# Software-pipelining the hi/lo split of CIN layers 1 and 2 on the Vector engine and TensorE, and moving chunk 0's layer-0 products to the Vector engine

A Trainium2 kernel in raw Bass, reviewed for correctness before it was run.

## The reference

~~~python
import numpy as np
import jax
import jax.numpy as jnp
def _softmax(x, axis=-1):
    return jax.nn.softmax(x, axis=axis)
def _gelu(x):
    return jax.nn.gelu(x, approximate=True)
def _silu(x):
    return jax.nn.silu(x)
def _sigmoid(x):
    return jax.nn.sigmoid(x)
def _layernorm(x, axis=-1, eps=1e-05):
    m = jnp.mean(x, axis=axis, keepdims=True)
    v = jnp.var(x, axis=axis, keepdims=True)
    return (x - m) / jnp.sqrt(v + eps)
def _scatter_add(tgt, idx, src, axis=0):
    return tgt.at[idx].add(src)
def _segment_sum(src, seg, n):
    return jax.ops.segment_sum(src, seg, n)
kernel_name = 'mk_dlrm_tower_d1_rec_r8_fc60b7'
def setup_inputs(seed: int=0):
    np.random.seed(seed)
    _w = jnp.asarray
    def _rec_inputs():
        import jax
        import jax.numpy as jnp
        _tk = jax.random.key(seed)
        dense_ctx = jax.random.normal(jax.random.fold_in(_tk, 190), (512, 16), jnp.float32)
        ids = jnp.stack([jax.random.randint(jax.random.fold_in(_tk, 200 + f), (512,), 0, v, jnp.int32) for f, v in enumerate([1250, 1000, 1250, 125000, 1250, 1000, 12500, 1000, 12500, 1000, 1250, 1250, 1000, 1000, 125000, 1250, 1250, 1000, 1250, 1250, 1000, 1250, 12500, 125000, 125000, 1250, 1000, 1000, 125000, 125000, 1000, 12500, 125000, 12500, 1250, 1000, 12500, 125000, 12500])], axis=1)
        tbl_0 = 0.05 * jax.random.normal(jax.random.fold_in(_tk, 500 + 0), (1250, 16), jnp.float32)
        tbl_1 = 0.05 * jax.random.normal(jax.random.fold_in(_tk, 500 + 1), (1000, 16), jnp.float32)
        tbl_2 = 0.05 * jax.random.normal(jax.random.fold_in(_tk, 500 + 2), (1250, 16), jnp.float32)
        tbl_3 = 0.05 * jax.random.normal(jax.random.fold_in(_tk, 500 + 3), (125000, 16), jnp.float32)
        tbl_4 = 0.05 * jax.random.normal(jax.random.fold_in(_tk, 500 + 4), (1250, 16), jnp.float32)
        tbl_5 = 0.05 * jax.random.normal(jax.random.fold_in(_tk, 500 + 5), (1000, 16), jnp.float32)
        tbl_6 = 0.05 * jax.random.normal(jax.random.fold_in(_tk, 500 + 6), (12500, 16), jnp.float32)
        tbl_7 = 0.05 * jax.random.normal(jax.random.fold_in(_tk, 500 + 7), (1000, 16), jnp.float32)
        tbl_8 = 0.05 * jax.random.normal(jax.random.fold_in(_tk, 500 + 8), (12500, 16), jnp.float32)
        tbl_9 = 0.05 * jax.random.normal(jax.random.fold_in(_tk, 500 + 9), (1000, 16), jnp.float32)
        tbl_10 = 0.05 * jax.random.normal(jax.random.fold_in(_tk, 500 + 10), (1250, 16), jnp.float32)
        tbl_11 = 0.05 * jax.random.normal(jax.random.fold_in(_tk, 500 + 11), (1250, 16), jnp.float32)
        tbl_12 = 0.05 * jax.random.normal(jax.random.fold_in(_tk, 500 + 12), (1000, 16), jnp.float32)
        tbl_13 = 0.05 * jax.random.normal(jax.random.fold_in(_tk, 500 + 13), (1000, 16), jnp.float32)
        tbl_14 = 0.05 * jax.random.normal(jax.random.fold_in(_tk, 500 + 14), (125000, 16), jnp.float32)
        tbl_15 = 0.05 * jax.random.normal(jax.random.fold_in(_tk, 500 + 15), (1250, 16), jnp.float32)
        tbl_16 = 0.05 * jax.random.normal(jax.random.fold_in(_tk, 500 + 16), (1250, 16), jnp.float32)
        tbl_17 = 0.05 * jax.random.normal(jax.random.fold_in(_tk, 500 + 17), (1000, 16), jnp.float32)
        tbl_18 = 0.05 * jax.random.normal(jax.random.fold_in(_tk, 500 + 18), (1250, 16), jnp.float32)
        tbl_19 = 0.05 * jax.random.normal(jax.random.fold_in(_tk, 500 + 19), (1250, 16), jnp.float32)
        tbl_20 = 0.05 * jax.random.normal(jax.random.fold_in(_tk, 500 + 20), (1000, 16), jnp.float32)
        tbl_21 = 0.05 * jax.random.normal(jax.random.fold_in(_tk, 500 + 21), (1250, 16), jnp.float32)
        tbl_22 = 0.05 * jax.random.normal(jax.random.fold_in(_tk, 500 + 22), (12500, 16), jnp.float32)
        tbl_23 = 0.05 * jax.random.normal(jax.random.fold_in(_tk, 500 + 23), (125000, 16), jnp.float32)
        tbl_24 = 0.05 * jax.random.normal(jax.random.fold_in(_tk, 500 + 24), (125000, 16), jnp.float32)
        tbl_25 = 0.05 * jax.random.normal(jax.random.fold_in(_tk, 500 + 25), (1250, 16), jnp.float32)
        tbl_26 = 0.05 * jax.random.normal(jax.random.fold_in(_tk, 500 + 26), (1000, 16), jnp.float32)
        tbl_27 = 0.05 * jax.random.normal(jax.random.fold_in(_tk, 500 + 27), (1000, 16), jnp.float32)
        tbl_28 = 0.05 * jax.random.normal(jax.random.fold_in(_tk, 500 + 28), (125000, 16), jnp.float32)
        tbl_29 = 0.05 * jax.random.normal(jax.random.fold_in(_tk, 500 + 29), (125000, 16), jnp.float32)
        tbl_30 = 0.05 * jax.random.normal(jax.random.fold_in(_tk, 500 + 30), (1000, 16), jnp.float32)
        tbl_31 = 0.05 * jax.random.normal(jax.random.fold_in(_tk, 500 + 31), (12500, 16), jnp.float32)
        tbl_32 = 0.05 * jax.random.normal(jax.random.fold_in(_tk, 500 + 32), (125000, 16), jnp.float32)
        tbl_33 = 0.05 * jax.random.normal(jax.random.fold_in(_tk, 500 + 33), (12500, 16), jnp.float32)
        tbl_34 = 0.05 * jax.random.normal(jax.random.fold_in(_tk, 500 + 34), (1250, 16), jnp.float32)
        tbl_35 = 0.05 * jax.random.normal(jax.random.fold_in(_tk, 500 + 35), (1000, 16), jnp.float32)
        tbl_36 = 0.05 * jax.random.normal(jax.random.fold_in(_tk, 500 + 36), (12500, 16), jnp.float32)
        tbl_37 = 0.05 * jax.random.normal(jax.random.fold_in(_tk, 500 + 37), (125000, 16), jnp.float32)
        tbl_38 = 0.05 * jax.random.normal(jax.random.fold_in(_tk, 500 + 38), (12500, 16), jnp.float32)
        _rk = jax.random.fold_in(_tk, 7)
        W_top1 = 0.0606339 * jax.random.normal(jax.random.fold_in(_tk, 801), (272, 512), jnp.float32)
        W_top2 = 0.0441942 * jax.random.normal(jax.random.fold_in(_tk, 802), (512, 256), jnp.float32)
        W_top3 = 0.0625 * jax.random.normal(jax.random.fold_in(_tk, 803), (256, 1), jnp.float32)
        b_top1 = jnp.zeros((512,), jnp.float32)
        b_top2 = jnp.zeros((256,), jnp.float32)
        return (dense_ctx, ids, tbl_0, tbl_1, tbl_2, tbl_3, tbl_4, tbl_5, tbl_6, tbl_7, tbl_8, tbl_9, tbl_10, tbl_11, tbl_12, tbl_13, tbl_14, tbl_15, tbl_16, tbl_17, tbl_18, tbl_19, tbl_20, tbl_21, tbl_22, tbl_23, tbl_24, tbl_25, tbl_26, tbl_27, tbl_28, tbl_29, tbl_30, tbl_31, tbl_32, tbl_33, tbl_34, tbl_35, tbl_36, tbl_37, tbl_38, W_top1, b_top1, W_top2, b_top2, W_top3)
    dense_ctx, ids, tbl_0, tbl_1, tbl_2, tbl_3, tbl_4, tbl_5, tbl_6, tbl_7, tbl_8, tbl_9, tbl_10, tbl_11, tbl_12, tbl_13, tbl_14, tbl_15, tbl_16, tbl_17, tbl_18, tbl_19, tbl_20, tbl_21, tbl_22, tbl_23, tbl_24, tbl_25, tbl_26, tbl_27, tbl_28, tbl_29, tbl_30, tbl_31, tbl_32, tbl_33, tbl_34, tbl_35, tbl_36, tbl_37, tbl_38, W_top1, b_top1, W_top2, b_top2, W_top3 = _rec_inputs()
    def _L0_rec_setup():
        import jax, jax.numpy as jnp
        import numpy as np
        B, F, D = (1024, 39, 16)
        HIDDEN = [128, 128, 128]
        def _cin(x, Ws, bs):
            F0 = x.shape[1]
            h = x
            outs = []
            n = len(Ws)
            for i, (W, b) in enumerate(zip(Ws, bs)):
                L = W.shape[-1]
                Fk = h.shape[1]
                Wr = W.reshape(F0, Fk, L)
                z = jnp.einsum('bfd,bgd->bfgd', x, h)
                cur = jax.nn.relu(jnp.einsum('bfgd,fgl->bld', z, Wr) + b[None, :, None])
                if i != n - 1:
                    h = cur[:, :L // 2]
                    direct = cur[:, L // 2:]
                else:
                    direct = cur
                outs.append(direct)
            return jnp.concatenate(outs, axis=1).sum(-1)
        key = jax.random.key(seed)
        ks = jax.random.split(key, 8)
        x = jax.random.normal(ks[0], (B, F, D), dtype=jnp.float32)
        field_nums = [F]
        Ws, bs = ([], [])
        for i, L in enumerate(HIDDEN):
            fan_in = field_nums[0] * field_nums[-1]
            lim = np.sqrt(6.0 / fan_in)
            Ws.append(jax.random.uniform(ks[1 + i], (fan_in, L), jnp.float32, -lim, lim))
            bs.append(jnp.zeros((L,), jnp.float32))
            field_nums.append(L // 2)
        return {'x': x, 'W0': Ws[0], 'W1': Ws[1], 'W2': Ws[2], 'b0': bs[0], 'b1': bs[1], 'b2': bs[2]}
    _L0_rec_all = _L0_rec_setup()
    _L0_rec_in = {k: v for k, v in _L0_rec_all.items() if k in ('W0', 'W1', 'W2', 'b0', 'b1', 'b2')}
    del _L0_rec_all
    return {'dense_ctx': dense_ctx, 'ids': ids, 'tbl_0': tbl_0, 'tbl_1': tbl_1, 'tbl_2': tbl_2, 'tbl_3': tbl_3, 'tbl_4': tbl_4, 'tbl_5': tbl_5, 'tbl_6': tbl_6, 'tbl_7': tbl_7, 'tbl_8': tbl_8, 'tbl_9': tbl_9, 'tbl_10': tbl_10, 'tbl_11': tbl_11, 'tbl_12': tbl_12, 'tbl_13': tbl_13, 'tbl_14': tbl_14, 'tbl_15': tbl_15, 'tbl_16': tbl_16, 'tbl_17': tbl_17, 'tbl_18': tbl_18, 'tbl_19': tbl_19, 'tbl_20': tbl_20, 'tbl_21': tbl_21, 'tbl_22': tbl_22, 'tbl_23': tbl_23, 'tbl_24': tbl_24, 'tbl_25': tbl_25, 'tbl_26': tbl_26, 'tbl_27': tbl_27, 'tbl_28': tbl_28, 'tbl_29': tbl_29, 'tbl_30': tbl_30, 'tbl_31': tbl_31, 'tbl_32': tbl_32, 'tbl_33': tbl_33, 'tbl_34': tbl_34, 'tbl_35': tbl_35, 'tbl_36': tbl_36, 'tbl_37': tbl_37, 'tbl_38': tbl_38, 'W_top1': W_top1, 'b_top1': b_top1, 'W_top2': W_top2, 'b_top2': b_top2, 'W_top3': W_top3, 'L0_rec_W0': _L0_rec_in['W0'], 'L0_rec_W1': _L0_rec_in['W1'], 'L0_rec_W2': _L0_rec_in['W2'], 'L0_rec_b0': _L0_rec_in['b0'], 'L0_rec_b1': _L0_rec_in['b1'], 'L0_rec_b2': _L0_rec_in['b2']}
def reference(dense_ctx, ids, tbl_0, tbl_1, tbl_2, tbl_3, tbl_4, tbl_5, tbl_6, tbl_7, tbl_8, tbl_9, tbl_10, tbl_11, tbl_12, tbl_13, tbl_14, tbl_15, tbl_16, tbl_17, tbl_18, tbl_19, tbl_20, tbl_21, tbl_22, tbl_23, tbl_24, tbl_25, tbl_26, tbl_27, tbl_28, tbl_29, tbl_30, tbl_31, tbl_32, tbl_33, tbl_34, tbl_35, tbl_36, tbl_37, tbl_38, W_top1, b_top1, W_top2, b_top2, W_top3, L0_rec_W0, L0_rec_W1, L0_rec_W2, L0_rec_b0, L0_rec_b1, L0_rec_b2):
    import jax
    import jax.numpy as jnp
    def _L0_rec_ref(x, W0, W1, W2, b0, b1, b2):
        import jax, jax.numpy as jnp
        import numpy as np
        B, F, D = (1024, 39, 16)
        HIDDEN = [128, 128, 128]
        def _cin(x, Ws, bs):
            F0 = x.shape[1]
            h = x
            outs = []
            n = len(Ws)
            for i, (W, b) in enumerate(zip(Ws, bs)):
                L = W.shape[-1]
                Fk = h.shape[1]
                Wr = W.reshape(F0, Fk, L)
                z = jnp.einsum('bfd,bgd->bfgd', x, h)
                cur = jax.nn.relu(jnp.einsum('bfgd,fgl->bld', z, Wr) + b[None, :, None])
                if i != n - 1:
                    h = cur[:, :L // 2]
                    direct = cur[:, L // 2:]
                else:
                    direct = cur
                outs.append(direct)
            return jnp.concatenate(outs, axis=1).sum(-1)
        return _cin(x, [W0, W1, W2], [b0, b1, b2])
    e = jnp.stack([tbl_0[ids[:, 0]], tbl_1[ids[:, 1]], tbl_2[ids[:, 2]], tbl_3[ids[:, 3]], tbl_4[ids[:, 4]], tbl_5[ids[:, 5]], tbl_6[ids[:, 6]], tbl_7[ids[:, 7]], tbl_8[ids[:, 8]], tbl_9[ids[:, 9]], tbl_10[ids[:, 10]], tbl_11[ids[:, 11]], tbl_12[ids[:, 12]], tbl_13[ids[:, 13]], tbl_14[ids[:, 14]], tbl_15[ids[:, 15]], tbl_16[ids[:, 16]], tbl_17[ids[:, 17]], tbl_18[ids[:, 18]], tbl_19[ids[:, 19]], tbl_20[ids[:, 20]], tbl_21[ids[:, 21]], tbl_22[ids[:, 22]], tbl_23[ids[:, 23]], tbl_24[ids[:, 24]], tbl_25[ids[:, 25]], tbl_26[ids[:, 26]], tbl_27[ids[:, 27]], tbl_28[ids[:, 28]], tbl_29[ids[:, 29]], tbl_30[ids[:, 30]], tbl_31[ids[:, 31]], tbl_32[ids[:, 32]], tbl_33[ids[:, 33]], tbl_34[ids[:, 34]], tbl_35[ids[:, 35]], tbl_36[ids[:, 36]], tbl_37[ids[:, 37]], tbl_38[ids[:, 38]]], axis=1)
    z = _L0_rec_ref(e, L0_rec_W0, L0_rec_W1, L0_rec_W2, L0_rec_b0, L0_rec_b1, L0_rec_b2)
    z = z.reshape(z.shape[0], -1)
    h = jnp.concatenate([z, dense_ctx], axis=1)
    h = jnp.maximum(h @ W_top1 + b_top1, 0.0)
    h = jnp.maximum(h @ W_top2 + b_top2, 0.0)
    y = h @ W_top3
    return y
_drawn_inputs = setup_inputs
def setup_inputs(seed=0):
    import zlib
    import numpy as np
    out = dict(_drawn_inputs(seed))
    spreads = {'b_top1': (0.0, 2.0),
     'b_top2': (0.0, 2.0),
     'L0_rec_b0': (0.0, 0.331),
     'L0_rec_b1': (0.0, 0.487),
     'L0_rec_b2': (0.0, 0.8)}
    factors = {'tbl_0': 8.0,
     'tbl_1': 8.0,
     'tbl_2': 8.0,
     'tbl_3': 8.0,
     'tbl_4': 8.0,
     'tbl_5': 8.0,
     'tbl_6': 8.0,
     'tbl_7': 8.0,
     'tbl_8': 8.0,
     'tbl_9': 8.0,
     'tbl_10': 8.0,
     'tbl_11': 8.0,
     'tbl_12': 8.0,
     'tbl_13': 8.0,
     'tbl_14': 8.0,
     'tbl_15': 8.0,
     'tbl_16': 8.0,
     'tbl_17': 8.0,
     'tbl_18': 8.0,
     'tbl_19': 8.0,
     'tbl_20': 8.0,
     'tbl_21': 8.0,
     'tbl_22': 8.0,
     'tbl_23': 8.0,
     'tbl_24': 8.0,
     'tbl_25': 8.0,
     'tbl_26': 8.0,
     'tbl_27': 8.0,
     'tbl_28': 8.0,
     'tbl_29': 8.0,
     'tbl_30': 8.0,
     'tbl_31': 8.0,
     'tbl_32': 8.0,
     'tbl_33': 8.0,
     'tbl_34': 8.0,
     'tbl_35': 8.0,
     'tbl_36': 8.0,
     'tbl_37': 8.0,
     'tbl_38': 8.0,
     'L0_rec_W0': 8.0,
     'L0_rec_W1': 5.653,
     'L0_rec_W2': 4.807,
     'dense_ctx': 8.0}
    for name, (base, spread) in spreads.items():
        noise = np.random.default_rng([zlib.crc32(name.encode()), seed]).standard_normal(out[name].shape)
        drawn = base * np.exp(spread * noise) if base else spread * noise
        out[name] = jnp.asarray(drawn.astype(out[name].dtype))
    for name, factor in factors.items():
        out[name] = (out[name] * factor).astype(out[name].dtype)
    return out
~~~

## The kernel before

This version passed the check below.

~~~python
from contextlib import ExitStack
from itertools import cycle
import concourse.bass as bass
import concourse.mybir as mybir
F32 = mybir.dt.float32
F32R = mybir.dt.float32r
I32 = mybir.dt.int32
ALU = mybir.AluOpType
ACT = mybir.ActivationFunctionType
AX_X = mybir.AxisListType.X
P = 128
F = 39
D = 16
B = 512
CB = 32
CN = CB * D
CHUNKS = B // CB
PAIRS = CHUNKS // 2
HALF = 64
L = 128
OFFS = 20
J0 = 3
R0 = J0 * F
T0 = -(-OFFS // J0)
R0_LAST = (OFFS - J0 * (T0 - 1)) * F
T1 = -(-F // 2)
G = 4
H = 2
NG1 = -(-T1 // G)
K0 = -(-T0 // H)
XROWS = 60
NG = 10
GF = P // CB
DOUBLE = 2
C_RING = 4
HL_RING = 2
HL0_RING = K0
TOP = 512
TOP2 = 256
DENSE = 16
def build(nc, table, ids, bases, w0a, w0b, w1s, w1f, w2s, w2f, biases, denseT, wt1, bt1, wt2, bt2, wt3, out):
    ctx = ExitStack()
    with ctx:
        def sb(name, shape, dt=F32):
            return ctx.enter_context(nc.sbuf_tensor(name, shape, dt))
        def bank(name):
            return ctx.enter_context(nc.psum_tensor(name, [P, CN], F32))
        def sem(name):
            return ctx.enter_context(nc.semaphore(name))
        xT = [nc.dram_tensor(f"xT{q}", [XROWS, CN], F32, kind="Internal") for q in range(2)]
        ids_sb = sb("ids_sb", [P, CHUNKS * NG], I32)
        bases_sb = sb("bases_sb", [P, NG], I32)
        rows_sb = sb("rows_sb", [P, 2, NG], I32)
        emb = sb("emb", [P, 2, NG, D])
        xa = sb("xa", [R0, CN])
        xb = sb("xb", [R0, T0, CN])
        xrep = sb("xrep", [P, NG1 + DOUBLE, G, CN])
        zf = sb("zf", [P, C_RING, H, CN])
        hl = sb("hl", [P, HL_RING, 2, H, CN], F32R)
        z0 = sb("z0", [R0, 2, H, CN])
        hl0 = sb("hl0", [R0, HL0_RING, 2, H, CN], F32R)
        w0_sb = sb("w0_sb", [R0, 2, T0, L], F32R)
        w1_sb = sb("w1_sb", [P, 2, NG1, H, L], F32R)
        w2_sb = sb("w2_sb", [P, 2, NG1, H, L], F32R)
        w1f_sb = sb("w1f_sb", [P, NG1, H, L])
        w2f_sb = sb("w2f_sb", [P, NG1, H, L])
        bias_sb = sb("bias_sb", [P, 3])
        direct01 = sb("direct01", [P, 2, CN])
        direct2 = sb("direct2", [P, CN])
        sums01 = sb("sums01", [P, B])
        sums2 = sb("sums2", [P, B])
        dense_sb = sb("dense_sb", [DENSE, B])
        wt1_sb = sb("wt1_sb", [P, 2, TOP])
        wt1d_sb = sb("wt1d_sb", [DENSE, TOP])
        wt2_sb = sb("wt2_sb", [P, TOP // P, TOP2])
        wt3_sb = sb("wt3_sb", [P, TOP2 // P])
        bt1_sb = sb("bt1_sb", [P, TOP // P])
        bt2_sb = sb("bt2_sb", [P, TOP2 // P])
        w0_in0 = z0[:, 0].rearrange("p h n -> p (h n)")[:, 0:T0 * L]
        w0_in1 = z0[:, 1].rearrange("p h n -> p (h n)")[:, 0:T0 * L]
        zf_flat = zf[:].rearrange("p r h n -> p (r h n)")
        NW = NG1 * H * L
        w1_in_sb = zf_flat[:, 0:NW]
        w2_in_sb = zf_flat[:, NW:2 * NW]
        top1 = zf_flat[:, 0:TOP // P * B].rearrange("p (m b) -> p m b", b=B)
        top2 = zf_flat[:, TOP // P * B:(TOP + TOP2) // P * B].rearrange("p (m b) -> p m b", b=B)
        y_sb = zf_flat[0:1, (TOP + TOP2) // P * B:((TOP + TOP2) // P + 1) * B]
        acc = [bank("acc0"), bank("acc1")]
        h1 = bank("h1")
        h2 = bank("h2")
        zs = ctx.enter_context(nc.psum_tensor("zs", [P, 2, H, CN], F32))
        ids_in = sem("ids_in")
        small_in = sem("small_in")
        w0_in = sem("w0_in")
        w12_in = sem("w12_in")
        top_in = sem("top_in")
        w_step = sem("w_step")
        rows_ready = sem("rows_ready")
        gathers_begun = sem("gathers_begun")
        copies_begun = sem("copies_begun")
        gathered = [sem(f"gathered{q}") for q in range(2)]
        xT_written = [sem(f"xT_written{q}") for q in range(2)]
        x0_loaded = sem("x0_loaded")
        xrep_loaded = [sem(f"xrep_loaded{g}") for g in range(NG1 + DOUBLE)]
        zf_made = sem("zf_made")
        zf_free = sem("zf_free")
        zs_made = sem("zs_made")
        hi_made = sem("hi_made")
        lo_made = sem("lo_made")
        hl_free = sem("hl_free")
        z0_made = sem("z0_made")
        hi0_made = sem("hi0_made")
        lo0_made = sem("lo0_made")
        hl0_free = sem("hl0_free")
        h1_ready = sem("h1_ready")
        h2_ready = sem("h2_ready")
        direct01_ready = sem("direct01_ready")
        direct2_ready = sem("direct2_ready")
        sums01_done = sem("sums01_done")
        sums2_done = sem("sums2_done")
        top_done = sem("top_done")
        top_relu = sem("top_relu")
        y_done = sem("y_done")
        y_out = sem("y_out")
        block = ctx.enter_context(nc.Block())
        def group(layer, c, g):
            return c * (2 * NG1) + ((layer - 1) * NG1 + g)
        def over_pairs(eng, pair):
            pair(0, True, False)
            with eng.Fori(1, PAIRS - 1) as i:
                pair(i, False, False)
            pair(PAIRS - 1, False, True)
        def known(c, *values):
            return isinstance(c, int) and c in values
        def xrep_slot(q, g):
            return q * DOUBLE + g if g < DOUBLE else g + DOUBLE
        def tiles0(k):
            return min(H, T0 - H * k)
        @block.sync
        def _(sp):
            sp.dma_start(ids_sb[:], ids).then_inc(ids_in, 16)
            sp.dma_start(bases_sb[:], bases).then_inc(ids_in, 16)
            sp.dma_start(bias_sb[:], biases).then_inc(small_in, 16)
            sp.dma_start(w0_in0, w0a.rearrange("p t l -> p (t l)")).then_inc(w0_in, 16)
            sp.dma_start(w0_in1, w0b.rearrange("p t l -> p (t l)")).then_inc(w0_in, 16)
            sp.dma_start(w1_in_sb, w1s).then_inc(w12_in, 16)
            sp.dma_start(w2_in_sb, w2s).then_inc(w12_in, 16)
            def transpose_x(i, q):
                sp.wait_ge(gathered[q], (i + 1) * (NG * 16))
                sp.sem_inc(copies_begun, 1)
                if not known(i, 0):
                    sp.wait_ge(x0_loaded, (i * 2 + q - 1) * (2 * J0 * 16))
                    sp.sem_inc(copies_begun, 1)
                    for g in range(NG1):
                        sp.wait_ge(xrep_loaded[xrep_slot(q, g)], (i if g < DOUBLE else i * 2 + q - 1) * 32)
                        sp.sem_inc(copies_begun, 1)
                for row0, rows in ((0, F), (F, XROWS - F)):
                    for a in range(GF):
                        n = (rows - 1 - a) // GF + 1
                        dst = bass.AP(tensor=xT[q], offset=(row0 + a) * CN,
                                      ap=[[D, CB], [GF * CN, n], [1, D]])
                        sp.dma_start(dst, emb[a * CB:(a + 1) * CB, q, 0:n, :]).then_inc(xT_written[q], 16)
                sp.wait_ge(xT_written[q], (i + 1) * (2 * GF * 16))
                sp.sem_inc(copies_begun, 1)
            def load_x0(i, q):
                c = i * 2 + q
                if not known(c, 0):
                    sp.wait_ge(z0_made, c * K0)
                for j in range(J0):
                    rows = slice(j * F, (j + 1) * F)
                    sp.dma_start(xa[rows, :], xT[q].ap()[0:F, :]).then_inc(x0_loaded, 16)
                    window = bass.AP(tensor=xT[q], offset=j * CN, ap=[[CN, F], [J0 * CN, T0], [1, CN]])
                    sp.dma_start(xb[rows, :, :], window).then_inc(x0_loaded, 16)
            def load_xrep(i, q, groups):
                c = i * 2 + q
                for g in groups:
                    back = 2 if g < DOUBLE else 1
                    if not (isinstance(c, int) and c < back):
                        sp.wait_ge(zf_made, group(2, c - back, g + 1))
                    for a in range(2):
                        src = bass.AP(tensor=xT[q], offset=(2 * G * g + a) * CN,
                                      ap=[[0, HALF], [2 * CN, G], [1, CN]])
                        slot = xrep_slot(q, g)
                        sp.dma_start(xrep[a * HALF:(a + 1) * HALF, slot, :, :], src).then_inc(xrep_loaded[slot], 16)
            early, late = range(DOUBLE), range(DOUBLE, NG1)
            transpose_x(0, 0)
            load_x0(0, 0)
            load_xrep(0, 0, range(NG1))
            sp.dma_start(w1f_sb[:].rearrange("p g h l -> p (g h l)"), w1f).then_inc(w12_in, 16)
            sp.dma_start(w2f_sb[:].rearrange("p g h l -> p (g h l)"), w2f).then_inc(w12_in, 16)
            transpose_x(0, 1)
            load_x0(0, 1)
            sp.dma_start(dense_sb[:], denseT).then_inc(top_in, 16)
            sp.dma_start(wt1_sb[0:HALF, 0, :], wt1[HALF:P, :]).then_inc(top_in, 16)
            sp.dma_start(wt1_sb[HALF:P, 0, :], wt1[0:HALF, :]).then_inc(top_in, 16)
            sp.dma_start(wt1_sb[:, 1, :], wt1[P:2 * P, :]).then_inc(top_in, 16)
            sp.dma_start(wt1d_sb[:], wt1[2 * P:, :]).then_inc(top_in, 16)
            sp.dma_start(wt2_sb[:], wt2.rearrange("(k p) n -> p k n", p=P)).then_inc(top_in, 16)
            sp.dma_start(wt3_sb[:], wt3).then_inc(top_in, 16)
            sp.dma_start(bt1_sb[:], bt1).then_inc(top_in, 16)
            sp.dma_start(bt2_sb[:], bt2).then_inc(top_in, 16)
            def pair(i, first, last):
                for q in range(2):
                    if last and q == 1:
                        break
                    i1, q1 = (i, 1) if q == 0 else (i + 1, 0)
                    load_xrep(i1, q1, early)
                    if not last:
                        transpose_x(i + 1, q)
                        load_x0(i + 1, q)
                    load_xrep(i1, q1, late)
            over_pairs(sp, pair)
            sp.wait_ge(y_done, 1)
            sp.dma_start(out.rearrange("b o -> o b"), y_sb).then_inc(y_out, 16)
            sp.wait_ge(y_out, 16)
        @block.gpsimd
        def _(pool):
            def gather(i, q):
                if not known(i, 0):
                    pool.wait_ge(xT_written[q], i * (2 * GF * 16))
                pool.tensor_tensor(rows_sb[:, q, :], ids_sb[:, bass.ds((i * 2 + q) * NG, NG)],
                                   bases_sb[:], ALU.add).then_inc(rows_ready, 1)
                pool.wait_ge(rows_ready, i * 2 + (q + 1))
                pool.sem_inc(gathers_begun, 1)
                for g in range(NG):
                    n = min(P, (F - GF * g) * CB)
                    pool.indirect_dma_start(
                        out=emb[0:n, q, g, :], out_offset=None, in_=table,
                        in_offset=bass.IndirectOffsetOnAxis(ap=rows_sb[0:n, q, g:g + 1], axis=0),
                    ).then_inc(gathered[q], 16)
            def layer0(i, q):
                c = i * 2 + q
                def product(k):
                    n, at = tiles0(k), c * K0 + k
                    if not (isinstance(at, int) and at < 2):
                        pool.wait_ge(lo0_made, at - 1)
                    pool.tensor_tensor(z0[:, k % 2, 0:n, :], xb[:, H * k:H * k + n, :],
                                       xa[:].unsqueeze(1).to_broadcast([R0, n, CN]),
                                       ALU.mult).then_inc(z0_made, 1)
                def rest(k):
                    n = tiles0(k)
                    pool.wait_ge(hi0_made, c * K0 + (k + 1))
                    pool.tensor_tensor(hl0[:, k, 1, 0:n, :], z0[:, k % 2, 0:n, :],
                                       hl0[:, k, 0, 0:n, :].bitcast(F32),
                                       ALU.subtract).then_inc(lo0_made, 1)
                pool.wait_ge(x0_loaded, (c + 1) * (2 * J0 * 16))
                for k in range(K0):
                    product(k)
                    if k:
                        rest(k - 1)
                rest(K0 - 1)
            pool.wait_ge(ids_in, 32)
            gather(0, 0)
            gather(0, 1)
            pool.wait_ge(w_step, 3)
            def pair(i, first, last):
                for q in range(2):
                    layer0(i, q)
                    if not last:
                        gather(i + 1, q)
            over_pairs(pool, pair)
        @block.vector
        def _(dve):
            h_of = {1: h1, 2: h2}
            def products(dst, layer, c, q, g, half, made):
                in0 = xrep[:, xrep_slot(q, g), half * H:(half + 1) * H, :]
                dve.tensor_tensor(dst, in0, h_of[layer][:].unsqueeze(1).to_broadcast([P, H, CN]),
                                  ALU.mult).then_inc(made, 1)
            def group_products(layer, c, q, g):
                at = group(layer, c, g)
                if not (isinstance(at, int) and at < 2):
                    dve.wait_ge(lo_made, at - 1)
                products(zs[:, g_of[0] % 2], layer, c, q, g, 0, zs_made)
                dve.wait_ge(zf_free, at + 1)
                products(zf[:, g_of[0] % C_RING], layer, c, q, g, 1, zf_made)
                slot = g_of[0] % HL_RING
                dve.wait_ge(hi_made, at + 1)
                dve.tensor_tensor(hl[:, slot, 1], zs[:, g_of[0] % 2], hl[:, slot, 0].bitcast(F32),
                                  ALU.subtract).then_inc(lo_made, 1)
                g_of[0] += 1
            def sum_over_d(sums, direct, c, done):
                dve.tensor_reduce(sums[:, bass.ds(c * CB, CB)],
                                  direct.rearrange("p (b d) -> p b d", d=D), AX_X,
                                  ALU.add).then_inc(done, 1)
            def layer2_sums(c):
                dve.wait_ge(direct2_ready, c + 1)
                sum_over_d(sums2, direct2[:], c, sums2_done)
            def split_weights(dst, src, step):
                hi, lo = dst
                dve.tensor_copy(hi, src).then_inc(w_step, 1)
                dve.wait_ge(w_step, step + 1)
                dve.tensor_tensor(lo, src, hi.bitcast(F32), ALU.subtract).then_inc(w_step, 1)
            dve.wait_ge(w0_in, 32)
            dve.tensor_tensor(w0_in0, w0_in0, w0_in1, ALU.add).then_inc(w_step, 1)
            dve.wait_ge(w_step, 1)
            flat0 = [w0_sb[:, s].rearrange("p t l -> p (t l)") for s in range(2)]
            split_weights(flat0, w0_in0, 1)
            dve.wait_ge(w12_in, 64)
            for n, (w, src) in enumerate(((w1_sb, w1_in_sb), (w2_sb, w2_in_sb))):
                split_weights([w[:, s].rearrange("p g h l -> p (g h l)") for s in range(2)], src, 3 + 2 * n)
            dve.wait_ge(w_step, 7)
            g_of = [0]
            def pair(i, first, last):
                for q in range(2):
                    c = i * 2 + q
                    dve.wait_ge(h1_ready, (c + 1) * 2)
                    for g in range(NG1):
                        dve.wait_ge(xrep_loaded[xrep_slot(q, g)], (i + 1 if g < DOUBLE else c + 1) * 32)
                        group_products(1, c, q, g)
                    if not (first and q == 0):
                        layer2_sums(c - 1)
                    dve.wait_ge(h2_ready, (c + 1) * 2)
                    for g in range(NG1):
                        group_products(2, c, q, g)
                        if g == 1:
                            dve.wait_ge(direct01_ready, (c + 1) * 2)
                            sum_over_d(sums01, direct01[:, q], c, sums01_done)
            over_pairs(dve, pair)
            layer2_sums(CHUNKS - 1)
        @block.tensor
        def _(pe):
            pe.sem_inc(zf_free, C_RING)
            pe.sem_inc(hl_free, HL_RING)
            pe.sem_inc(hl0_free, HL0_RING)
            banks = cycle(acc)
            g_of = [0]
            def layer0(c, bank_read):
                bank = next(banks)
                if bank_read is not None:
                    pe.wait_ge(*bank_read)
                for k in range(K0):
                    n = tiles0(k)
                    pe.wait_ge(hi0_made, c * K0 + (k + 1))
                    for part_w, part_z in ((1, 0), (0, 0), (0, 1)):
                        if part_z:
                            pe.wait_ge(lo0_made, c * K0 + (k + 1))
                        for u in range(n):
                            t = H * k + u
                            rows = R0_LAST if t == T0 - 1 else R0
                            mm = pe.matmul(bank[:], w0_sb[0:rows, part_w, t, :], hl0[0:rows, k, part_z, u, :],
                                           start=(t == 0 and part_w == 1),
                                           stop=(t == T0 - 1 and part_z == 1))
                    mm.then_inc(hl0_free, 1)
            def layer12(layer, c, bank_read):
                w, wf = ((w1_sb, w1f_sb), (w2_sb, w2f_sb))[layer - 1]
                bank = next(banks)
                pe.wait_ge(*bank_read)
                for g in range(NG1):
                    at = group(layer, c, g)
                    pe.wait_ge(zf_made, at + 1)
                    for u in range(H):
                        rows = HALF if g == NG1 - 1 and u == H - 1 else P
                        mm = pe.matmul(bank[:], wf[0:rows, g, u, :], zf[0:rows, g_of[0] % C_RING, u, :],
                                       start=(g == 0 and u == 0), stop=False)
                    mm.then_inc(zf_free, 1)
                    pe.wait_ge(hi_made, at + 1)
                    slot = g_of[0] % HL_RING
                    for part_w, part_z in ((1, 0), (0, 0), (0, 1)):
                        if part_z:
                            pe.wait_ge(lo_made, at + 1)
                        for u in range(H):
                            mm = pe.matmul(bank[:], w[:, part_w, g, u, :], hl[:, slot, part_z, u, :],
                                           start=False, stop=(g == NG1 - 1 and u == H - 1 and part_z == 1))
                    mm.then_inc(hl_free, 1)
                    g_of[0] += 1
            pe.wait_ge(w_step, 7)
            layer0(0, None)
            def pair(i, first, last):
                for q in range(2):
                    c = i * 2 + q
                    end = last and q == 1
                    layer12(1, c, (w12_in, 64) if first and q == 0 else (direct01_ready, c * 2 + 1))
                    if not end:
                        layer0(c + 1, (direct01_ready, 1) if first and q == 0 else (direct2_ready, c))
                    layer12(2, c, (direct2_ready, c) if end else (direct01_ready, c * 2 + 2))
            over_pairs(pe, pair)
            pe.wait_ge(top_in, 9 * 16)
            pe.wait_ge(sums01_done, CHUNKS)
            pe.wait_ge(sums2_done, CHUNKS)
            for m in range(TOP // P):
                cols = slice(m * P, (m + 1) * P)
                pe.matmul(zs[:, m // 2, m % 2, :], wt1_sb[:, 0, cols], sums01[:], start=True, stop=False)
                pe.matmul(zs[:, m // 2, m % 2, :], wt1_sb[:, 1, cols], sums2[:], start=False, stop=False)
                pe.matmul(zs[:, m // 2, m % 2, :], wt1d_sb[:, cols], dense_sb[:], start=False,
                          stop=True).then_inc(top_done, 1)
            pe.wait_ge(direct2_ready, CHUNKS)
            for k in range(TOP // P):
                pe.wait_ge(top_relu, k + 1)
                for m in range(TOP2 // P):
                    mm = pe.matmul(acc[m][:], wt2_sb[:, k, m * P:(m + 1) * P], top1[:, k, :],
                                   start=(k == 0), stop=(k == TOP // P - 1))
                    if k == TOP // P - 1:
                        mm.then_inc(top_done, 1)
            for k in range(TOP2 // P):
                pe.wait_ge(top_relu, TOP // P + k + 1)
                mm = pe.matmul(zs[0:1, 0, 0, :], wt3_sb[:, k:k + 1], top2[:, k, :],
                               start=(k == 0), stop=(k == TOP2 // P - 1))
            mm.then_inc(top_done, 1)
        @block.scalar
        def _(act):
            lo, hi = slice(0, HALF), slice(HALF, P)
            banks = cycle(acc)
            g_of = [0]
            def relu(dst, src, rows, layer):
                return act.activation(dst, src, ACT.Relu, bias=bias_sb[rows, layer:layer + 1])
            def split0(c, k):
                n = tiles0(k)
                act.wait_ge(hl0_free, c * K0 + (k + 1))
                act.wait_ge(z0_made, c * K0 + (k + 1))
                act.copy(hl0[:, k, 0, 0:n, :], z0[:, k % 2, 0:n, :]).then_inc(hi0_made, 1)
            def split12(layer, c, g):
                at = group(layer, c, g)
                act.wait_ge(hl_free, at + 1)
                act.wait_ge(zs_made, at + 1)
                act.copy(hl[:, g_of[0] % HL_RING, 0], zs[:, g_of[0] % 2]).then_inc(hi_made, 1)
                g_of[0] += 1
            def layer0(c, q):
                bank = next(banks)
                act.wait_ge(hl0_free, HL0_RING + (c + 1) * K0)
                if not known(c, 0):
                    act.wait_ge(zf_made, group(1, c - 1, NG1))
                relu(h1[lo, :], bank[lo, :], lo, 0).then_inc(h1_ready, 1)
                relu(h1[hi, :], bank[lo, :], lo, 0).then_inc(h1_ready, 1)
                if not known(c, 0, 1):
                    act.wait_ge(sums01_done, c - 1)
                relu(direct01[hi, q, :], bank[hi, :], hi, 0).then_inc(direct01_ready, 1)
            def layer1(c, q):
                bank = next(banks)
                act.wait_ge(hl_free, group(1, c, NG1) + HL_RING)
                if not known(c, 0):
                    act.wait_ge(zf_made, group(2, c - 1, NG1))
                relu(h2[lo, :], bank[lo, :], lo, 1).then_inc(h2_ready, 1)
                relu(h2[hi, :], bank[lo, :], lo, 1).then_inc(h2_ready, 1)
                relu(direct01[lo, q, :], bank[hi, :], hi, 1).then_inc(direct01_ready, 1)
            def layer2(c, bank):
                act.wait_ge(hl_free, group(2, c, NG1) + HL_RING)
                if not known(c, 0):
                    act.wait_ge(sums2_done, c)
                relu(direct2[:], bank[:], slice(0, P), 2).then_inc(direct2_ready, 1)
            act.wait_ge(small_in, 16)
            for k in range(K0):
                split0(0, k)
            layer0(0, 0)
            split0(1, 0)
            split0(1, 1)
            layer2_bank = [None]
            def pair(i, first, last):
                for q in range(2):
                    c = i * 2 + q
                    end = last and q == 1
                    for g in range(NG1):
                        split12(1, c, g)
                        if g in (1, 3) and not end:
                            split0(c + 1, 2 + g // 2)
                        if g == 3 and not (first and q == 0):
                            layer2(c - 1, layer2_bank[0])
                    layer1(c, q)
                    for g in range(NG1):
                        split12(2, c, g)
                        if g == 2 and not end:
                            layer0(c + 1, 1 - q)
                        if g in (2, 4) and not last:
                            split0(c + 2, g // 2 - 1)
                    layer2_bank[0] = next(banks)
            over_pairs(act, pair)
            layer2(CHUNKS - 1, layer2_bank[0])
            act.wait_ge(top_in, 9 * 16)
            for m in range(TOP // P):
                act.wait_ge(top_done, m + 1)
                act.activation(top1[:, m, :], zs[:, m // 2, m % 2, :], ACT.Relu,
                               bias=bt1_sb[:, m:m + 1]).then_inc(top_relu, 1)
            for m in range(TOP2 // P):
                act.wait_ge(top_done, TOP // P + m + 1)
                act.activation(top2[:, m, :], acc[m][:], ACT.Relu,
                               bias=bt2_sb[:, m:m + 1]).then_inc(top_relu, 1)
            act.wait_ge(top_done, TOP // P + TOP2 // P + 1)
            act.copy(y_sb, zs[0:1, 0, 0, :]).then_inc(y_done, 1)
def kernel(**inputs):
    import numpy as np
    import concourse.bacc as bacc
    from concourse.bass_utils import run_bass_kernel_spmd
    a = {n: np.asarray(v) for n, v in inputs.items()}
    tables = [a[f"tbl_{f}"] for f in range(F)]
    first_row = np.cumsum([0] + [t.shape[0] for t in tables[:-1]])
    ids = np.zeros((B, NG * GF), np.int32)
    ids[:, :F] = a["ids"]
    ids = ids.reshape(CHUNKS, CB, NG, GF).transpose(3, 1, 0, 2).reshape(P, CHUNKS * NG)
    bases = np.zeros(NG * GF, np.int32)
    bases[:F] = first_row
    bases = np.repeat(bases.reshape(NG, GF).T, CB, axis=0)
    w0 = a["L0_rec_W0"].reshape(F, F, L)
    w0a = np.zeros((J0, F, T0, L), w0.dtype)
    w0b = np.zeros((J0, F, T0, L), w0.dtype)
    f = np.arange(F)
    for k in range(OFFS):
        t, j = divmod(k, J0)
        w0a[j, :, t] = w0[f, (f + k) % F]
        if k:
            w0b[j, :, t] = w0[(f + k) % F, f]
    w12 = []
    for name in ("L0_rec_W1", "L0_rec_W2"):
        w = np.zeros((NG1 * G * P, L), a[name].dtype)
        w[:F * HALF] = a[name]
        w = w.reshape(NG1, 2, H, P, L).transpose(1, 3, 0, 2, 4).reshape(2, P, NG1 * H * L)
        w12.append((w[0], w[1]))
    arrays = {
        "table": np.concatenate(tables, axis=0),
        "ids": ids,
        "bases": bases,
        "w0a": w0a.reshape(R0, T0, L),
        "w0b": w0b.reshape(R0, T0, L),
        "w1s": w12[0][0],
        "w1f": w12[0][1],
        "w2s": w12[1][0],
        "w2f": w12[1][1],
        "biases": np.stack([a["L0_rec_b0"], a["L0_rec_b1"], a["L0_rec_b2"]], axis=1),
        "denseT": a["dense_ctx"].T,
        "wt1": a["W_top1"],
        "bt1": a["b_top1"].reshape(TOP // P, P).T,
        "wt2": a["W_top2"],
        "bt2": a["b_top2"].reshape(TOP2 // P, P).T,
        "wt3": a["W_top3"].reshape(TOP2 // P, P).T,
    }
    arrays = {n: np.ascontiguousarray(v) for n, v in arrays.items()}
    nc = bacc.Bacc("TRN2", target_bir_lowering=False, num_devices=1)
    args = {n: nc.dram_tensor(n, v.shape, mybir.dt.from_np(v.dtype), kind="ExternalInput").ap()
            for n, v in arrays.items()}
    y = nc.dram_tensor("y", (B, 1), F32, kind="ExternalOutput").ap()
    build(nc, out=y, **args)
    r = run_bass_kernel_spmd(nc, [arrays], core_ids=[0])
    return r.results[0]["y"]
~~~

## The change

The change takes the wait for ScalarE's rounded copy off the critical path. For each group, the Vector engine now makes the plain product first, then the product to be split, and subtracts the remainder one group later; TensorE likewise runs each remainder pass one group later. The `sums01` reduction moves into the next chunk. Chunk 0's layer-0 products and remainders run on the Vector engine at start-up, so GpSimd can go on gathering, and the full-precision weights are loaded earlier.

~~~diff
--- before.py
+++ after.py
@@ -135,8 +135,17 @@
         def xrep_slot(q, g):
             return q * DOUBLE + g if g < DOUBLE else g + DOUBLE
         def tiles0(k):
             return min(H, T0 - H * k)
+        def product0(eng, k):
+            n = tiles0(k)
+            eng.tensor_tensor(z0[:, k % 2, 0:n, :], xb[:, H * k:H * k + n, :],
+                              xa[:].unsqueeze(1).to_broadcast([R0, n, CN]), ALU.mult).then_inc(z0_made, 1)
+        def rest0(eng, c, k):
+            n = tiles0(k)
+            eng.wait_ge(hi0_made, c * K0 + (k + 1))
+            eng.tensor_tensor(hl0[:, k, 1, 0:n, :], z0[:, k % 2, 0:n, :], hl0[:, k, 0, 0:n, :].bitcast(F32),
+                              ALU.subtract).then_inc(lo0_made, 1)
         @block.sync
         def _(sp):
             sp.dma_start(ids_sb[:], ids).then_inc(ids_in, 16)
             sp.dma_start(bases_sb[:], bases).then_inc(ids_in, 16)
@@ -144,8 +153,10 @@
             sp.dma_start(w0_in0, w0a.rearrange("p t l -> p (t l)")).then_inc(w0_in, 16)
             sp.dma_start(w0_in1, w0b.rearrange("p t l -> p (t l)")).then_inc(w0_in, 16)
             sp.dma_start(w1_in_sb, w1s).then_inc(w12_in, 16)
             sp.dma_start(w2_in_sb, w2s).then_inc(w12_in, 16)
+            sp.dma_start(w1f_sb[:].rearrange("p g h l -> p (g h l)"), w1f).then_inc(w12_in, 16)
+            sp.dma_start(w2f_sb[:].rearrange("p g h l -> p (g h l)"), w2f).then_inc(w12_in, 16)
             def transpose_x(i, q):
                 sp.wait_ge(gathered[q], (i + 1) * (NG * 16))
                 sp.sem_inc(copies_begun, 1)
                 if not known(i, 0):
@@ -175,9 +186,9 @@
                 c = i * 2 + q
                 for g in groups:
                     back = 2 if g < DOUBLE else 1
                     if not (isinstance(c, int) and c < back):
-                        sp.wait_ge(zf_made, group(2, c - back, g + 1))
+                        sp.wait_ge(zs_made, group(2, c - back, g + 1))
                     for a in range(2):
                         src = bass.AP(tensor=xT[q], offset=(2 * G * g + a) * CN,
                                       ap=[[0, HALF], [2 * CN, G], [1, CN]])
                         slot = xrep_slot(q, g)
@@ -185,10 +196,8 @@
             early, late = range(DOUBLE), range(DOUBLE, NG1)
             transpose_x(0, 0)
             load_x0(0, 0)
             load_xrep(0, 0, range(NG1))
-            sp.dma_start(w1f_sb[:].rearrange("p g h l -> p (g h l)"), w1f).then_inc(w12_in, 16)
-            sp.dma_start(w2f_sb[:].rearrange("p g h l -> p (g h l)"), w2f).then_inc(w12_in, 16)
             transpose_x(0, 1)
             load_x0(0, 1)
             sp.dma_start(dense_sb[:], denseT).then_inc(top_in, 16)
             sp.dma_start(wt1_sb[0:HALF, 0, :], wt1[HALF:P, :]).then_inc(top_in, 16)
@@ -229,34 +238,22 @@
                         in_offset=bass.IndirectOffsetOnAxis(ap=rows_sb[0:n, q, g:g + 1], axis=0),
                     ).then_inc(gathered[q], 16)
             def layer0(i, q):
                 c = i * 2 + q
-                def product(k):
-                    n, at = tiles0(k), c * K0 + k
-                    if not (isinstance(at, int) and at < 2):
-                        pool.wait_ge(lo0_made, at - 1)
-                    pool.tensor_tensor(z0[:, k % 2, 0:n, :], xb[:, H * k:H * k + n, :],
-                                       xa[:].unsqueeze(1).to_broadcast([R0, n, CN]),
-                                       ALU.mult).then_inc(z0_made, 1)
-                def rest(k):
-                    n = tiles0(k)
-                    pool.wait_ge(hi0_made, c * K0 + (k + 1))
-                    pool.tensor_tensor(hl0[:, k, 1, 0:n, :], z0[:, k % 2, 0:n, :],
-                                       hl0[:, k, 0, 0:n, :].bitcast(F32),
-                                       ALU.subtract).then_inc(lo0_made, 1)
                 pool.wait_ge(x0_loaded, (c + 1) * (2 * J0 * 16))
                 for k in range(K0):
-                    product(k)
+                    pool.wait_ge(lo0_made, c * K0 + k - 1)
+                    product0(pool, k)
                     if k:
-                        rest(k - 1)
-                rest(K0 - 1)
+                        rest0(pool, c, k - 1)
+                rest0(pool, c, K0 - 1)
             pool.wait_ge(ids_in, 32)
             gather(0, 0)
             gather(0, 1)
-            pool.wait_ge(w_step, 3)
             def pair(i, first, last):
                 for q in range(2):
-                    layer0(i, q)
+                    if not (first and q == 0):
+                        layer0(i, q)
                     if not last:
                         gather(i + 1, q)
             over_pairs(pool, pair)
         @block.vector
@@ -267,25 +264,29 @@
                 dve.tensor_tensor(dst, in0, h_of[layer][:].unsqueeze(1).to_broadcast([P, H, CN]),
                                   ALU.mult).then_inc(made, 1)
             def group_products(layer, c, q, g):
                 at = group(layer, c, g)
+                dve.wait_ge(zf_free, at + 1)
+                products(zf[:, g_of[0] % C_RING], layer, c, q, g, 1, zf_made)
                 if not (isinstance(at, int) and at < 2):
                     dve.wait_ge(lo_made, at - 1)
                 products(zs[:, g_of[0] % 2], layer, c, q, g, 0, zs_made)
-                dve.wait_ge(zf_free, at + 1)
-                products(zf[:, g_of[0] % C_RING], layer, c, q, g, 1, zf_made)
-                slot = g_of[0] % HL_RING
-                dve.wait_ge(hi_made, at + 1)
-                dve.tensor_tensor(hl[:, slot, 1], zs[:, g_of[0] % 2], hl[:, slot, 0].bitcast(F32),
+                g_of[0] += 1
+            def group_rest(layer, c, g, back):
+                n = g_of[0] - 1 - back
+                dve.wait_ge(hi_made, group(layer, c, g) + 1)
+                dve.tensor_tensor(hl[:, n % HL_RING, 1], zs[:, n % 2], hl[:, n % HL_RING, 0].bitcast(F32),
                                   ALU.subtract).then_inc(lo_made, 1)
-                g_of[0] += 1
             def sum_over_d(sums, direct, c, done):
                 dve.tensor_reduce(sums[:, bass.ds(c * CB, CB)],
                                   direct.rearrange("p (b d) -> p b d", d=D), AX_X,
                                   ALU.add).then_inc(done, 1)
             def layer2_sums(c):
                 dve.wait_ge(direct2_ready, c + 1)
                 sum_over_d(sums2, direct2[:], c, sums2_done)
+            def layer01_sums(c, q):
+                dve.wait_ge(direct01_ready, (c + 1) * 2)
+                sum_over_d(sums01, direct01[:, q], c, sums01_done)
             def split_weights(dst, src, step):
                 hi, lo = dst
                 dve.tensor_copy(hi, src).then_inc(w_step, 1)
                 dve.wait_ge(w_step, step + 1)
@@ -294,29 +295,44 @@
             dve.tensor_tensor(w0_in0, w0_in0, w0_in1, ALU.add).then_inc(w_step, 1)
             dve.wait_ge(w_step, 1)
             flat0 = [w0_sb[:, s].rearrange("p t l -> p (t l)") for s in range(2)]
             split_weights(flat0, w0_in0, 1)
+            def chunk0_layer0():
+                dve.wait_ge(x0_loaded, 2 * J0 * 16)
+                dve.wait_ge(w_step, 7)
+                product0(dve, 0)
+                product0(dve, 1)
+                for k in range(K0):
+                    rest0(dve, 0, k)
+                    if k + 2 < K0:
+                        dve.wait_ge(lo0_made, k + 1)
+                        product0(dve, k + 2)
             dve.wait_ge(w12_in, 64)
             for n, (w, src) in enumerate(((w1_sb, w1_in_sb), (w2_sb, w2_in_sb))):
                 split_weights([w[:, s].rearrange("p g h l -> p (g h l)") for s in range(2)], src, 3 + 2 * n)
-            dve.wait_ge(w_step, 7)
+            chunk0_layer0()
             g_of = [0]
             def pair(i, first, last):
                 for q in range(2):
                     c = i * 2 + q
                     dve.wait_ge(h1_ready, (c + 1) * 2)
                     for g in range(NG1):
                         dve.wait_ge(xrep_loaded[xrep_slot(q, g)], (i + 1 if g < DOUBLE else c + 1) * 32)
                         group_products(1, c, q, g)
+                        if g:
+                            group_rest(1, c, g - 1, 1)
+                    group_rest(1, c, NG1 - 1, 0)
                     if not (first and q == 0):
                         layer2_sums(c - 1)
+                        layer01_sums(c - 1, 1 - q)
                     dve.wait_ge(h2_ready, (c + 1) * 2)
                     for g in range(NG1):
                         group_products(2, c, q, g)
-                        if g == 1:
-                            dve.wait_ge(direct01_ready, (c + 1) * 2)
-                            sum_over_d(sums01, direct01[:, q], c, sums01_done)
+                        if g:
+                            group_rest(2, c, g - 1, 1)
+                    group_rest(2, c, NG1 - 1, 0)
             over_pairs(dve, pair)
+            layer01_sums(CHUNKS - 1, 1)
             layer2_sums(CHUNKS - 1)
         @block.tensor
         def _(pe):
             pe.sem_inc(zf_free, C_RING)
@@ -344,26 +360,32 @@
             def layer12(layer, c, bank_read):
                 w, wf = ((w1_sb, w1f_sb), (w2_sb, w2f_sb))[layer - 1]
                 bank = next(banks)
                 pe.wait_ge(*bank_read)
+                def split_pass(g, back, part_w, part_z):
+                    slot = (g_of[0] - 1 - back) % HL_RING
+                    for u in range(H):
+                        mm = pe.matmul(bank[:], w[:, part_w, g, u, :], hl[:, slot, part_z, u, :],
+                                       start=False, stop=(g == NG1 - 1 and u == H - 1 and part_z == 1))
+                    return mm
+                def rest_pass(g, back):
+                    pe.wait_ge(lo_made, group(layer, c, g) + 1)
+                    split_pass(g, back, 0, 1).then_inc(hl_free, 1)
                 for g in range(NG1):
                     at = group(layer, c, g)
                     pe.wait_ge(zf_made, at + 1)
                     for u in range(H):
                         rows = HALF if g == NG1 - 1 and u == H - 1 else P
                         mm = pe.matmul(bank[:], wf[0:rows, g, u, :], zf[0:rows, g_of[0] % C_RING, u, :],
                                        start=(g == 0 and u == 0), stop=False)
                     mm.then_inc(zf_free, 1)
+                    g_of[0] += 1
                     pe.wait_ge(hi_made, at + 1)
-                    slot = g_of[0] % HL_RING
-                    for part_w, part_z in ((1, 0), (0, 0), (0, 1)):
-                        if part_z:
-                            pe.wait_ge(lo_made, at + 1)
-                        for u in range(H):
-                            mm = pe.matmul(bank[:], w[:, part_w, g, u, :], hl[:, slot, part_z, u, :],
-                                           start=False, stop=(g == NG1 - 1 and u == H - 1 and part_z == 1))
-                    mm.then_inc(hl_free, 1)
-                    g_of[0] += 1
+                    split_pass(g, 0, 1, 0)
+                    split_pass(g, 0, 0, 0)
+                    if g:
+                        rest_pass(g - 1, 1)
+                rest_pass(NG1 - 1, 0)
             pe.wait_ge(w_step, 7)
             layer0(0, None)
             def pair(i, first, last):
                 for q in range(2):
@@ -417,9 +439,9 @@
             def layer0(c, q):
                 bank = next(banks)
                 act.wait_ge(hl0_free, HL0_RING + (c + 1) * K0)
                 if not known(c, 0):
-                    act.wait_ge(zf_made, group(1, c - 1, NG1))
+                    act.wait_ge(zs_made, group(1, c - 1, NG1))
                 relu(h1[lo, :], bank[lo, :], lo, 0).then_inc(h1_ready, 1)
                 relu(h1[hi, :], bank[lo, :], lo, 0).then_inc(h1_ready, 1)
                 if not known(c, 0, 1):
                     act.wait_ge(sums01_done, c - 1)
@@ -427,9 +449,9 @@
             def layer1(c, q):
                 bank = next(banks)
                 act.wait_ge(hl_free, group(1, c, NG1) + HL_RING)
                 if not known(c, 0):
-                    act.wait_ge(zf_made, group(2, c - 1, NG1))
+                    act.wait_ge(zs_made, group(2, c - 1, NG1))
                 relu(h2[lo, :], bank[lo, :], lo, 1).then_inc(h2_ready, 1)
                 relu(h2[hi, :], bank[lo, :], lo, 1).then_inc(h2_ready, 1)
                 relu(direct01[lo, q, :], bank[hi, :], hi, 1).then_inc(direct01_ready, 1)
             def layer2(c, bank):
~~~

## The check

The check is the build for the chip, then a run in the instruction-level simulator with its race detector on. The run must end, and the outputs must be finite and agree with the reference within bounds. The ways it can end:

A. it passes
B. a data race: two accesses to the same memory (SBUF, PSUM or DRAM) that nothing orders, a PSUM bank conflict among them
C. a semaphore race: a wait that different increments can meet, or an increment or clear that is not ordered with a wait and can change what the wait sees
D. deadlock or hang: instructions wait on each other for ever, whether the build finds the cycle, the simulator stops, or the run times out
E. NaN or inf turns up in an output or on the way
F. wrong values: finite, but they differ from the reference by more than the check allows
G. a read of memory that was never written or still holds another tile's data, or an access out of bounds
H. the build refuses the kernel: no space, an operand or instruction that the hardware rules do not allow, or a check of the builder such as low-precision accumulation
I. the chip stops the program with an error

## The review, before the run

**`z0`, `lo0_made`, `z0_made` (now fed by two engines) carry the most risk.**
- In chunk 0 the Vector engine raises `z0_made` to 4 and `lo0_made` to 4. GpSimd continues from chunk 1.
- GpSimd's first product waits for `x0_loaded` 192. SP issues those loads only after `sp.wait_ge(z0_made, c * K0)` = 4, so increment 5 follows increment 4.
- Its first remainder comes after `pool.wait_ge(lo0_made, c * K0 + k - 1)` with c=1, k=1, which is 4. Increment 5 of `lo0_made` is therefore ordered too.
- The k=0 wait is 3, so chunk 0's tile 2 in `z0[:, 0]` has been subtracted. ScalarE's read of it precedes that through `hi0_made`.
- On the Vector engine, `dve.wait_ge(lo0_made, k + 1)` stands before `product0(dve, k + 2)` rewrites the slot.
- `z0` overlays the staged W0. The Vector engine waits for `w_step` 7 first, and GpSimd inherits that order through `lo0_made`, so dropping its `w_step` 3 wait is safe.

**`hl0`.** GpSimd's chunk 1 remainder waits for `hi0_made` 5. ScalarE needed `hl0_free` 5 for that, meaning TensorE had finished chunk 0, k=0.

**`zs` (two slots, two banks each).** The product for group `at` waits for `lo_made >= at - 1`, so remainder at-2 is done. In program order that remainder precedes product `at`, so the engine never waits on its own future. ScalarE's read precedes it through `hi_made`. In flight, the engines touch different slots.

**`hl` (two slots).** ScalarE waits for `hl_free >= at + 1`, starting from 2, so TensorE has finished remainder pass at-2. `hl_free` now sits on the delayed pass, which is the last reader of the slot. That pass precedes group `at` and itself waits for `lo_made` of at-2, and nothing ahead of it on TensorE needs ScalarE's split of group `at`, so no cycle arises.

**Slot arithmetic.**
- On the Vector engine `n = g_of[0] - 1 - back` gives N-1 inside the loop and N after it.
- TensorE uses the same form after its own increment, and `zf` is indexed before the increment.
- A pair advances 20 groups, divisible by both 4 and 2, so the loop body's traced slots hold.

**`zf`.** `zf_free >= at + 1` with 4 initial credits means group at-4 has been read. The W1/W2 staging overlay is covered by `w_step` 7.

**`xrep`, `h1`, `h2`.** The split product is now the second reader in each group, so the waits moved from `zf_made` to `zs_made` with the same counts. The Vector engine runs in order, so `zs_made` covers both reads.

**Accumulation.** `start` is on the first `zf` matmul. `stop` is on the last matmul of `rest_pass(NG1 - 1, 0)`, which also raises `hl_free`. ScalarE's `group(...) + HL_RING` therefore still means the bank is complete.

**`direct01`.**
- Chunk c-1 is summed after layer 1 of chunk c, from slot `1 - q`, which is correct.
- ScalarE overwrites that slot in `layer0(c+1)`, during layer 2 of chunk c, after `sums01_done >= c`. The sum comes earlier in the Vector engine's program.
- The count is 15 in the loop plus the final `layer01_sums(CHUNKS - 1, 1)`, giving 16 as TensorE expects.

**Start-up deadlock.**
- All four `w12_in` loads are issued before any SP wait.
- `x0_loaded` 96 needs only the gathers and the transpose copies.
- `z0_made` 4 needs ScalarE's `split0(0, 0)` and `split0(0, 1)`, which need TensorE's initial credits.
- GpSimd's early `gather(1, 0)` waits for `xT_written[0]` 128, so `emb` is free.

**Steady state.** Delaying a remainder makes it wait for the next group's `xrep_loaded`. Those loads depend on the previous chunk's products and on layer-0 products already made possible, not on this remainder.

**Top MLP.** `zs` and `zf` are reused after both sums finish and through `top_done`. The last remainder precedes both sums.

**Operands and numerics.** Each Vector instruction has at most one PSUM input, which keeps the limit in the Trainium skill's "PSUM — Partial Sum Buffer". SBUF pairs start at partition 0. The same terms are summed in another order.

The place that deserves the least trust is the handover of `z0_made` and `lo0_made` between engines. It closes by the waits quoted above.

A 88%, B 4%, C 3%, D 3%, E 0.3%, F 0.7%, G 0.3%, H 0.5%, I 0.2%

Forecast: A

## The result

The version passed the check.

## An earlier try

An earlier version of this change failed with a data race:

~~~text
RaceCondition: Single-core race (core 0)
WRITE(xrep) without proper synchronization with prior op READ(xrep) which is DVE instruction #37, but this WRITE is only synchronized with DVE instructions through #36. The current op is SDMA packets on HWDGE queue of SP (qSPDynamicHW) engines 0,1,2,3,4,5,6,7,8,9,10,11,12,13,14,15 (#74 on engine 0).
Prior Instruction I-818 : DVE TensorTensor wait:S[lo_made]>=6 out=[dt.float32@zs_set+1024:[[2048, 128], [1, 1024]]] in=[dt.float32@xrep_set+8192:[[14336, 128], [1, 1024]], dt.float32@h2_set:[[512, 128], [0, 2], [1, 512]]] op=AluOpType.mult  update:S[zs_made]++1
Current Instruction I-153 :  SP DMACopy wait:S[zf_made]>=8 out=[dt.float32@xrep_set+8192:[[14336, 64], [512, 4], [1, 512]]] in=[dt.float32@xT1_set+8192:[[0, 64], [1024, 4], [1, 512]]] queue=qSPDynamicHW mode=Copy oob_is_err=True cce_op=AluOpType.bypass single_packet=False ant_dge_precooked=False  update:S[xrep_loaded4]+=16
~~~

From that version to this one:

~~~diff
--- before.py
+++ after.py
@@ -187,7 +187,7 @@
                 for g in groups:
                     back = 2 if g < DOUBLE else 1
                     if not (isinstance(c, int) and c < back):
-                        sp.wait_ge(zf_made, group(2, c - back, g + 1))
+                        sp.wait_ge(zs_made, group(2, c - back, g + 1))
                     for a in range(2):
                         src = bass.AP(tensor=xT[q], offset=(2 * G * g + a) * CN,
                                       ap=[[0, HALF], [2 * CN, G], [1, CN]])
@@ -440,7 +440,7 @@
                 bank = next(banks)
                 act.wait_ge(hl0_free, HL0_RING + (c + 1) * K0)
                 if not known(c, 0):
-                    act.wait_ge(zf_made, group(1, c - 1, NG1))
+                    act.wait_ge(zs_made, group(1, c - 1, NG1))
                 relu(h1[lo, :], bank[lo, :], lo, 0).then_inc(h1_ready, 1)
                 relu(h1[hi, :], bank[lo, :], lo, 0).then_inc(h1_ready, 1)
                 if not known(c, 0, 1):
@@ -450,7 +450,7 @@
                 bank = next(banks)
                 act.wait_ge(hl_free, group(1, c, NG1) + HL_RING)
                 if not known(c, 0):
-                    act.wait_ge(zf_made, group(2, c - 1, NG1))
+                    act.wait_ge(zs_made, group(2, c - 1, NG1))
                 relu(h2[lo, :], bank[lo, :], lo, 1).then_inc(h2_ready, 1)
                 relu(h2[hi, :], bank[lo, :], lo, 1).then_inc(h2_ready, 1)
                 relu(direct01[lo, q, :], bank[hi, :], hi, 1).then_inc(direct01_ready, 1)
~~~

## Which parts matter

Each of these was run through the same check:

- the change without its part at lines 179 to 251 (from `sp.wait_ge(zf_made, group(2, c - back, g + 1))`) of the kernel before: failed with a data race ("RaceCondition: Single-core race (core 0) / READ(w1f_sb) without proper synchronization with prior op WRITE(w1f_sb) that updates w12_in to 80, but this READ only waited on w12_in >= 64. The prior op is SDMA packets on HWDGE queue of SP (qSPDynamicHW) engines 0,1,2,3,4,5,6,7,8,9,10,11,12,13,14,15 (#33 on engine 0). / Prior Instruction I-89 :  SP DMACopy out=[dt.float32@w1f_sb_set:[[1280, 128], [1, 1280]]] in=[dt.float32@w1f_set:[[1280, 128], [1, 1280]]] queue=qSPDynamicHW mode=Copy oob_is_err=True cce_op=AluOpType.bypass single_packet=False ant_dge_precook")
- the change without its part at lines 356 to 431 (from `pe.wait_ge(hi_made, at + 1)`) of the kernel before: passed the check

## Why

**The `xrep` wait is a place the runs decide.** `group_products` now issues the `zf` product first and the `zs` product second, and both read the same `xrep` slot. The release must therefore cover the second reader, as `sp.wait_ge(zs_made, group(2, c - back, g + 1))` does.

The earlier try kept `zf_made` there. Its report can be counted out:
- `xrep_set+8192` with 2048 elements per slot is slot 4, which is `g` = 2. The source `xT1` makes this an odd chunk's load, and the wait of 8 makes that chunk 1.
- The wait is `group(2, 0, 3)` = 5 + 3 = 8.
- The reader takes `h2` and waits for `lo_made` >= 6. That fits `at` = 7, which is layer 2 of chunk 0 with `g` = 2.
- `zf_made` = 8 is raised by the `zf` product of that group. The `zs` product comes after it, and nothing ordered its read before the load.

With the same count on `zs_made`, the Vector engine's order covers both reads.

**The two ScalarE waits were changed at the same time but do not decide the result.** The run without lines 356 to 431 kept `zf_made` in ScalarE's `layer0` and `layer1`, and it passed. The code shows why:
- Before `layer0(c + 1, 1 - q)`, ScalarE has run `split12(2, c, 2)`, whose `zs_made` wait lies past every layer-1 product of chunk c.
- Before `layer1(c, q)` it has run all five `split12(1, c, g)`, which lie past layer 2 of chunk c-1.

The old `h1` and `h2` reads were therefore already ordered.

**TensorE's delayed remainder pass is not needed for correctness.** The same run restored the old inner loop. There TensorE waits for remainder `at` within group `at`. Except at the last group of a layer, the Vector engine reaches that remainder after the products of `at + 1`, which need `zf` credits, `lo_made >= at` and, in layer 1, the `xrep` load; none of these waits on that remainder. No cycle forms.

**The weight loads had to be moved, not copied.** The run without lines 179 to 251 kept the late `w1f` and `w2f` loads beside the new early ones. Four early loads bring `w12_in` to 64. The late `w1f` load then rewrites `w1f_sb` and raises the count to 80, while TensorE waits only for 64. That is the race reported. This run also restored the old `xrep` wait, but it failed on `w1f_sb` and so says nothing more about `xrep`.

**`zs` and `hl` reuse.** `dve.wait_ge(lo_made, at - 1)` means remainder at-2 is done, and the Vector engine has already issued that one. A wait for `at` would ask for remainder at-1, which for `g` > 0 stands later in the same program, and the engine would wait on itself (not run). Slots come from `n = g_of[0] - 1 - back`. A pair advances 20 groups, a multiple of both 2 and 4, so the loop body's traced slots stay right.

**Chunk 0's handover.** The Vector engine raises `z0_made` and `lo0_made` to 4.
- GpSimd's first product waits for `x0_loaded` 192. SP issues those loads only after `z0_made` 4.
- Its first remainder follows the `lo0_made` wait of 4 + 1 - 1 = 4.

Increment 5 of each semaphore thus follows increment 4. Taking chunk 1's `lo0_made` wait one lower at `k` = 1 would let GpSimd write `z0[:, 1]` before chunk 0's remainder `k` = 3 had read it (not run).

**`direct01`.** Slot `1 - q` is summed before layer 2 of chunk c, and ScalarE's rewrite waits for `sums01_done` >= c. Fifteen sums in the pairs and one after them make TensorE's 16.

**Not settled.** No run disturbs the chunk 0 handover, the `lo_made` distance or the moved sum. Those rest on the pass and on the counts above. No timing is shown, so whether the delayed TensorE pass helps is open.

## On a chip

The pass gives no timing. By the Trainium skill's "SBUF — State Buffer", a Vector instruction with two SBUF inputs contends with a GpSimd instruction that reads SBUF, so chunk 0's layer-0 products and remainders, whose two inputs lie in SBUF, could stall against GpSimd; no chip trace is shown. The layer 1 and 2 products take `h1` or `h2` from PSUM and so have one SBUF input. Nothing shown compares the chip's rounding of the float32r split with the simulator's.

## The review in hindsight

The forecast was right. The step that decided it is "The split product is now the second reader in each group, so the waits moved from `zf_made` to `zs_made` with the same counts", followed by the remark that the Vector engine's order covers both reads. That is exactly the point on which the earlier try failed.

Two points were looser. The review treated `xrep`, `h1` and `h2` alike. The run that kept `zf_made` in the two ScalarE waits passed, and ScalarE's earlier `split12` waits already covered them. It also checked the early `w12_in` loads only for deadlock. It did not say that the late loads of the same tiles were gone, which is what keeps the count of 64 a safe release.

It put least trust in the handover of `z0_made` and `lo0_made`. Its counts there hold, but no run weakened the waits at that place.

## What to carry to other kernels

When two reads of one buffer are put in a new order, find every wait that frees the buffer and check that it covers the read that is now last as well as the other one; the count can stay the same and still be wrong on the old semaphore. When a load is moved earlier, make sure the old one is gone: a second load of the same tile can raise the semaphore past the value its readers wait for and write under them. Before calling a changed wait essential, see whether an earlier wait in the same engine's program already implies it.
